# Raw-Bass software-pipelined kernel for a three-layer GCN block plus a linear graph-attention block, with two-graph pairs, split float32r matmuls and hand-placed semaphores

A Trainium2 kernel in raw Bass, reviewed for correctness before it was run.

## The reference

~~~python
import numpy as np
import jax
import jax.numpy as jnp
def _softmax(x, axis=-1):
    return jax.nn.softmax(x, axis=axis)
def _gelu(x):
    return jax.nn.gelu(x, approximate=True)
def _silu(x):
    return jax.nn.silu(x)
def _sigmoid(x):
    return jax.nn.sigmoid(x)
def _layernorm(x, axis=-1, eps=1e-05):
    m = jnp.mean(x, axis=axis, keepdims=True)
    v = jnp.var(x, axis=axis, keepdims=True)
    return (x - m) / jnp.sqrt(v + eps)
def _scatter_add(tgt, idx, src, axis=0):
    return tgt.at[idx].add(src)
def _segment_sum(src, seg, n):
    return jax.ops.segment_sum(src, seg, n)
kernel_name = 'mk_adj_preln_d2_adj_r2_a3d46f'
def setup_inputs(seed: int=0):
    np.random.seed(seed)
    _w = jnp.asarray
    def _rec_inputs():
        import jax
        import jax.numpy as jnp
        _gk = jax.random.key(seed)
        x = -0.0003929 + 0.9999 * jax.random.normal(jax.random.fold_in(_gk, 1), (64, 128, 256), jnp.float32)
        _w = (1.0 + jnp.arange(128, dtype=jnp.float32)) ** (-0.5)
        _w = _w / _w.mean()
        _pij = jnp.clip(0.03125 * _w[:, None] * _w[None, :], 0.0, 1.0)
        _a = jax.random.uniform(jax.random.fold_in(_gk, 2), (64, 128, 128)) < _pij
        _a = jnp.logical_or(_a, jnp.swapaxes(_a, -1, -2))
        _a = jnp.logical_or(_a, jnp.eye(128, dtype=bool))
        _af = _a.astype(jnp.float32)
        _af = _af * jax.random.uniform(jax.random.fold_in(_gk, 3), (64, 128, 128), jnp.float32, 0.05, 1)
        adj = _af
        _nm = jnp.ones((64, 128), dtype=bool)
        nodemask = jnp.where(_nm, 1.0, 0.0).astype(jnp.float32)
        return (x, adj, nodemask)
    x, adj, nodemask = _rec_inputs()
    def _L0_gnn_setup():
        import jax, jax.numpy as jnp
        import numpy as np
        B, N, F_IN, F_HID, F_OUT = (32, 512, 256, 256, 256)
        def _gcn_layer(x, adj, W, b):
            support = jnp.einsum('bnf,fh->bnh', x, W)
            return jnp.einsum('bnm,bmh->bnh', adj, support) + b
        key = jax.random.key(seed)
        ks = jax.random.split(key, 8)
        def xavier(k, fan_in, fan_out):
            bound = float(np.sqrt(6.0 / (fan_in + fan_out)))
            return jax.random.uniform(k, (fan_in, fan_out), jnp.float32, -bound, bound)
        return {'batch_graph': jax.random.normal(ks[0], (B, N, F_IN), jnp.float32), 'adj': jax.random.uniform(ks[1], (B, N, N), jnp.float32), 'W1': xavier(ks[2], F_IN, F_HID), 'b1': jnp.zeros((F_HID,), jnp.float32), 'W2': xavier(ks[3], F_HID, F_HID), 'b2': jnp.zeros((F_HID,), jnp.float32), 'W3': xavier(ks[4], F_HID, F_OUT), 'b3': jnp.zeros((F_OUT,), jnp.float32)}
    _L0_gnn_all = _L0_gnn_setup()
    _L0_gnn_in = {k: v for k, v in _L0_gnn_all.items() if k in ('W1', 'b1', 'W2', 'b2', 'W3', 'b3')}
    del _L0_gnn_all
    def _L1_gnn_setup():
        import jax, jax.numpy as jnp
        import numpy as np
        B, N, IN_DIM, ATT_DIM = (2, 4096, 256, 256)
        key = jax.random.key(seed)
        k1, k2, k3, k4 = jax.random.split(key, 4)
        X = jax.random.normal(k1, (B, N, IN_DIM), dtype=jnp.float32)
        adj = jax.random.uniform(k2, (B, N, N), dtype=jnp.float32)
        mask = jnp.ones((B, N), dtype=jnp.float32)
        Wqk = jax.random.normal(k3, (IN_DIM, 2 * ATT_DIM), dtype=jnp.float32) / np.sqrt(IN_DIM)
        Wv = jax.random.normal(k4, (IN_DIM, IN_DIM), dtype=jnp.float32) / np.sqrt(IN_DIM)
        return {'X': X, 'adj': adj, 'mask': mask, 'Wqk': Wqk, 'Wv': Wv}
    _L1_gnn_all = _L1_gnn_setup()
    _L1_gnn_in = {k: v for k, v in _L1_gnn_all.items() if k in ('Wqk', 'Wv')}
    del _L1_gnn_all
    return {'x': x, 'adj': adj, 'nodemask': nodemask, 'L0_gnn_W1': _L0_gnn_in['W1'], 'L0_gnn_b1': _L0_gnn_in['b1'], 'L0_gnn_W2': _L0_gnn_in['W2'], 'L0_gnn_b2': _L0_gnn_in['b2'], 'L0_gnn_W3': _L0_gnn_in['W3'], 'L0_gnn_b3': _L0_gnn_in['b3'], 'L1_gnn_Wqk': _L1_gnn_in['Wqk'], 'L1_gnn_Wv': _L1_gnn_in['Wv']}
def reference(x, adj, nodemask, L0_gnn_W1, L0_gnn_b1, L0_gnn_W2, L0_gnn_b2, L0_gnn_W3, L0_gnn_b3, L1_gnn_Wqk, L1_gnn_Wv):
    import jax
    import jax.numpy as jnp
    def _L0_gnn_ref(batch_graph, adj, W1, b1, W2, b2, W3, b3):
        import jax, jax.numpy as jnp
        import numpy as np
        B, N, F_IN, F_HID, F_OUT = (32, 512, 256, 256, 256)
        def _gcn_layer(x, adj, W, b):
            support = jnp.einsum('bnf,fh->bnh', x, W)
            return jnp.einsum('bnm,bmh->bnh', adj, support) + b
        x = jax.nn.relu(_gcn_layer(batch_graph, adj, W1, b1))
        x = jax.nn.relu(_gcn_layer(x, adj, W2, b2))
        out = _gcn_layer(x, adj, W3, b3)
        return out
    def _L1_gnn_ref(X, adj, mask, Wqk, Wv):
        import jax, jax.numpy as jnp
        import numpy as np
        B, N, IN_DIM, ATT_DIM = (2, 4096, 256, 256)
        qk = X @ Wqk
        q, k = jnp.split(qk, 2, axis=-1)
        v = X @ Wv
        att_dim = q.shape[-1]
        inv_scale = 1.0 / jnp.sqrt(jnp.float32(att_dim))
        k_m = k * mask[:, :, None]
        agg = jnp.einsum('bij,bjd->bid', adj, k_m)
        w = inv_scale * mask * jnp.einsum('bid,bid->bi', q, agg)
        L = jax.nn.softmax(w, axis=1)[:, :, None] * v
        return L
    h = jnp.maximum(_layernorm(x, axis=-1), 0.0)
    x = x + _L0_gnn_ref(h, adj, L0_gnn_W1, L0_gnn_b1, L0_gnn_W2, L0_gnn_b2, L0_gnn_W3, L0_gnn_b3)
    h = jnp.maximum(_layernorm(x, axis=-1), 0.0)
    x = x + _L1_gnn_ref(h, adj, nodemask, L1_gnn_Wqk, L1_gnn_Wv)
    return x
_drawn_inputs = setup_inputs
def setup_inputs(seed=0):
    import zlib
    import numpy as np
    out = dict(_drawn_inputs(seed))
    spreads = {'L0_gnn_b1': (0.0, 0.1), 'L0_gnn_b2': (0.0, 0.8), 'L0_gnn_b3': (0.0, 2.0)}
    factors = {'L1_gnn_Wqk': 41.095, 'L1_gnn_Wv': 40.999}
    for name, (base, spread) in spreads.items():
        noise = np.random.default_rng([zlib.crc32(name.encode()), seed]).standard_normal(out[name].shape)
        drawn = base * np.exp(spread * noise) if base else spread * noise
        out[name] = jnp.asarray(drawn.astype(out[name].dtype))
    for name, factor in factors.items():
        out[name] = (out[name] * factor).astype(out[name].dtype)
    return out
~~~

## The kernel

A first version; none has passed the check yet.

The kernel runs both residual blocks for 64 graphs, two at a time, as a pipeline six rounds deep over five engines, with a hardware loop for the steady state and unrolled rounds at both ends. Every operand of the `halves` matmuls is split into a float32r high half and low half, and three passes (high·high and the two cross terms) give close to fp32 accuracy. The query and key weights are folded once into `m = Wq·Wkᵀ`, so the attention logit becomes a masked row sum of `h·m·hᵀ`. Buffers rotate in rings of two or four, several stages share a PSUM bank, and monotonic semaphores order every hand-over.

~~~python
from contextlib import ExitStack
import concourse.bass as bass
from concourse import mybir
F32 = mybir.dt.float32
F32R = mybir.dt.float32r
ALU = mybir.AluOpType
ACT = mybir.ActivationFunctionType
P = 128
GB = 2
RING = 4
EPS = 1e-5
D_LN1 = D_ADJT = 0
D_ZT = D_O1 = D_S2 = 1
D_O2 = D_S3 = D_X1 = 2
D_LN2 = D_H2T = D_TT = 3
D_SC = D_SOFTMAX = 4
D_P = D_V = 5
LAST_DELAY = 5
AHEAD = 2
class Pair:
    def __init__(self, i, c):
        self.i, self.c = i, c
    def back(self, n):
        return Pair(self.i, self.c - n)
    def exists(self, pairs):
        return not isinstance(self.i, int) or 0 <= self.c < pairs
    def number(self):
        return self.i * RING + self.c
    def done(self):
        return self.i * RING + (self.c + 1)
    def landed(self):
        return self.i * 16 + 16 * (self.c // RING + 1)
def gnn_kernel(nc, x, adj, mask, W1, b1, W2, b2, W3, b3, Wqk, Wv, out):
    B, N, F = x.shape
    assert N == P and F == 2 * P
    C = F // P
    PAIRS = B // GB
    SCALE = float(F) ** -0.5
    FIRST = D_X1 + RING
    LOOPS = (PAIRS - FIRST - AHEAD) // RING
    TAIL = FIRST + LOOPS * RING
    ROUNDS = PAIRS + LAST_DELAY
    with ExitStack() as ctx:
        def sb(name, shape, dt=F32):
            return ctx.enter_context(nc.sbuf_tensor(name, shape, dt))
        def ring(name, n, shape, dt=F32):
            return [sb(f"{name}{k}", shape, dt) for k in range(n)]
        def bank(name):
            return ctx.enter_context(nc.psum_tensor(name, [P, 512], F32))
        def sem(name):
            return ctx.enter_context(nc.semaphore(name))
        ident = sb("ident", [P, P])
        minus_half = sb("minus_half", [P, GB])
        b1_col = sb("b1_col", [P, C])
        b2_col = sb("b2_col", [P, C])
        b3_all = sb("b3_all", [P, GB, F])
        raw = {k: sb(f"{k}_raw", [P, C, F]) for k in ("w1", "w2", "w3", "wv")}
        qk_raw = sb("qk_raw", [P, C, 2 * F])
        qT = sb("qT", [P, C, F])
        kT = sb("kT", [P, C, F])
        hi = {k: sb(f"{k}_hi", [P, C, F], F32R) for k in ("w1", "w2", "w3", "wv", "m")}
        lo = {k: sb(f"{k}_lo", [P, C, F], F32R) for k in ("w1", "w2", "w3", "wv", "m")}
        x_in = ring("x_in", RING, [P, GB, F])
        adj_in = ring("adj_in", RING, [P, GB, P])
        mask_all = ring("mask_all", RING, [P, GB, P])
        mask_row = ring("mask_row", RING, [GB, P])
        adj_masked = ring("adj_masked", RING, [P, GB, P])
        x_b3 = ring("x_b3", RING, [P, GB, F])
        stats1 = ring("stats1", 2, [P, GB, 6])
        stats2 = ring("stats2", 2, [P, GB, 6])
        mv1 = ring("mv1", 2, [P, GB, 2])
        mv2 = ring("mv2", 2, [P, GB, 2])
        ve1 = ring("ve1", 2, [P, GB])
        ve2 = ring("ve2", 2, [P, GB])
        rstd1 = ring("rstd1", 2, [P, GB])
        rstd2 = ring("rstd2", 2, [P, GB])
        xn = ring("xn", 2, [P, GB, F])
        h_full = ring("h_full", 2, [P, GB, F])
        h_hi = ring("h_hi", 2, [P, GB, F], F32R)
        h_lo = ring("h_lo", 2, [P, GB, F], F32R)
        aT_hi = ring("aT_hi", RING, [P, GB, P], F32R)
        aT_lo = ring("aT_lo", RING, [P, GB, P], F32R)
        zT_hi = ring("zT_hi", 2, [P, C, GB, P], F32R)
        zT_lo = ring("zT_lo", 2, [P, C, GB, P], F32R)
        o1_full = ring("o1_full", 2, [P, C, GB, P])
        o1_hi = ring("o1_hi", 2, [P, C, GB, P], F32R)
        o1_lo = ring("o1_lo", 2, [P, C, GB, P], F32R)
        s2_hi = ring("s2_hi", 2, [P, GB, F], F32R)
        s2_lo = ring("s2_lo", 2, [P, GB, F], F32R)
        o2_full = ring("o2_full", 2, [P, C, GB, P])
        o2_hi = ring("o2_hi", 2, [P, C, GB, P], F32R)
        o2_lo = ring("o2_lo", 2, [P, C, GB, P], F32R)
        s3_hi = ring("s3_hi", 2, [P, GB, F], F32R)
        s3_lo = ring("s3_lo", 2, [P, GB, F], F32R)
        x1 = ring("x1", RING, [P, GB, F])
        x1n = ring("x1n", 2, [P, GB, F])
        h2T_hi = ring("h2T_hi", RING, [P, C, GB, P], F32R)
        h2T_lo = ring("h2T_lo", RING, [P, C, GB, P], F32R)
        tT_hi = ring("tT_hi", 2, [P, C, GB, P], F32R)
        tT_lo = ring("tT_lo", 2, [P, C, GB, P], F32R)
        weighed = ring("weighed", 2, [P, P])
        w_col = ring("w_col", 2, [P, GB])
        w_row = ring("w_row", 2, [GB, P])
        w_max = ring("w_max", 2, [GB, 1])
        w_negmax = ring("w_negmax", 2, [GB, 1])
        e_row = ring("e_row", 2, [GB, P])
        e_sum = ring("e_sum", 2, [GB, 1])
        e_inv = ring("e_inv", 2, [GB, 1])
        p_row = ring("p_row", 2, [GB, P])
        p_col = ring("p_col", 2, [P, GB])
        bank_zT_h2T = bank("bank_zT_h2T")
        bank_o2_s2 = bank("bank_o2_s2")
        bank_sc_x1 = bank("bank_sc_x1")
        bank_aT_tT = bank("bank_aT_tT")
        bank_v = bank("bank_v")
        bank_o1 = bank("bank_o1")
        bank_s3 = bank("bank_s3")
        bank_w = bank("bank_w")
        chunk_first = "p (c g n) -> p c g n"
        graph_first = "p (g f) -> p g f"
        ps_zT = bank_zT_h2T[:, :].rearrange(chunk_first, c=C, g=GB)
        ps_h2T = ps_zT
        ps_o2 = bank_o2_s2[:, :].rearrange(chunk_first, c=C, g=GB)
        ps_s2 = bank_o2_s2[:, :].rearrange(graph_first, g=GB)
        ps_sc = bank_sc_x1[:, 0:GB * P].rearrange(graph_first, g=GB)
        ps_x1 = bank_sc_x1[:, :].rearrange(graph_first, g=GB)
        ps_aT = bank_aT_tT[:, 0:GB * P].rearrange(graph_first, g=GB)
        ps_tT = bank_aT_tT[:, :].rearrange(chunk_first, c=C, g=GB)
        ps_v = bank_v[:, :].rearrange(graph_first, g=GB)
        ps_o1 = bank_o1[:, :].rearrange(chunk_first, c=C, g=GB)
        ps_s3 = bank_s3[:, :].rearrange(graph_first, g=GB)
        ps_wrow = bank_w[0:GB, 0:P]
        ps_pcol = bank_w[:, P:P + GB]
        ps_qT = bank_v[:, :].rearrange("p (c f) -> p c f", c=C)
        ps_kT = bank_o1[:, :].rearrange("p (c f) -> p c f", c=C)
        ps_m = bank_s3[:, :].rearrange("p (c f) -> p c f", c=C)
        weight_loaded = {k: sem(f"{k}_loaded") for k in ("w1", "w2", "w3", "wv", "qk")}
        bias_loaded = sem("bias_loaded")
        ident_zeroed = sem("ident_zeroed")
        const_made = sem("const_made")
        waits_passed = sem("waits_passed")
        weight_hi_made = sem("weight_hi_made")
        weight_lo_made = sem("weight_lo_made")
        qkT_transposed = sem("qkT_transposed")
        qT_copied = sem("qT_copied")
        kT_copied = sem("kT_copied")
        m_multiplied = sem("m_multiplied")
        x_loaded = [sem(f"x_loaded{k}") for k in range(RING)]
        adj_loaded = [sem(f"adj_loaded{k}") for k in range(RING)]
        mask_loaded = [sem(f"mask_loaded{k}") for k in range(RING)]
        row_loaded = [sem(f"row_loaded{k}") for k in range(RING)]
        out_stored = [sem(f"out_stored{k}") for k in range(RING)]
        adj_masked_made = sem("adj_masked_made")
        x_b3_made = sem("x_b3_made")
        stats1_made = sem("stats1_made")
        stats2_made = sem("stats2_made")
        mv1_made = sem("mv1_made")
        mv2_made = sem("mv2_made")
        ve1_made = sem("ve1_made")
        ve2_made = sem("ve2_made")
        rstd1_made = sem("rstd1_made")
        rstd2_made = sem("rstd2_made")
        xn_made = sem("xn_made")
        h_full_made = sem("h_full_made")
        h_hi_made = sem("h_hi_made")
        h_lo_made = sem("h_lo_made")
        aT_done = sem("aT_done")
        aT_hi_made = sem("aT_hi_made")
        aT_lo_made = sem("aT_lo_made")
        zT_done = sem("zT_done")
        zT_hi_made = sem("zT_hi_made")
        zT_lo_made = sem("zT_lo_made")
        o1_done = sem("o1_done")
        o1_full_made = sem("o1_full_made")
        o1_hi_made = sem("o1_hi_made")
        o1_lo_made = sem("o1_lo_made")
        s2_done = sem("s2_done")
        s2_hi_made = sem("s2_hi_made")
        s2_lo_made = sem("s2_lo_made")
        o2_done = sem("o2_done")
        o2_full_made = sem("o2_full_made")
        o2_hi_made = sem("o2_hi_made")
        o2_lo_made = sem("o2_lo_made")
        s3_done = sem("s3_done")
        s3_hi_made = sem("s3_hi_made")
        s3_lo_made = sem("s3_lo_made")
        x1_done = sem("x1_done")
        x1_made = sem("x1_made")
        x1n_made = sem("x1n_made")
        h2T_done = sem("h2T_done")
        h2T_hi_made = sem("h2T_hi_made")
        h2T_lo_made = sem("h2T_lo_made")
        tT_done = sem("tT_done")
        tT_hi_made = sem("tT_hi_made")
        tT_lo_made = sem("tT_lo_made")
        sc_done = sem("sc_done")
        w_col_made = sem("w_col_made")
        w_turned = sem("w_turned")
        w_row_made = sem("w_row_made")
        w_negmax_made = sem("w_negmax_made")
        e_made = sem("e_made")
        e_inv_made = sem("e_inv_made")
        p_row_made = sem("p_row_made")
        p_turned = sem("p_turned")
        p_col_made = sem("p_col_made")
        v_done = sem("v_done")
        out_made = sem("out_made")
        def standing_wait(eng, made, count):
            eng.wait_ge(made, count)
            eng.sem_inc(waits_passed, 1)
        def rounds(eng, one_round):
            for u in range(FIRST):
                one_round(lambda delay: Pair(0, u - delay))
            with eng.Fori(0, LOOPS, 1) as i:
                for j in range(RING):
                    one_round(lambda delay: Pair(i, FIRST + j - delay))
            for u in range(TAIL, ROUNDS):
                one_round(lambda delay: Pair(0, u - delay))
        block = ctx.enter_context(nc.Block())
        @block.sync
        def _(sp):
            def load(p):
                if not p.exists(PAIRS):
                    return
                k, old, first = p.c % RING, p.back(RING), p.number() * GB
                again = old.exists(PAIRS)
                if again:
                    sp.wait_ge(xn_made, old.done())
                    sp.wait_ge(x_b3_made, old.done())
                sp.dma_start(x_in[k][:], x[bass.ds(first, GB)].rearrange("g n f -> n g f")).then_inc(x_loaded[k], 16)
                if again:
                    sp.wait_ge(aT_done, old.done())
                    sp.wait_ge(adj_masked_made, old.done())
                sp.dma_start(adj_in[k][:], adj[bass.ds(first, GB)].rearrange("g n m -> n g m")).then_inc(adj_loaded[k], 16)
                sp.dma_start(mask_all[k][:], mask[bass.ds(first, GB)].partition_broadcast(P)).then_inc(mask_loaded[k], 16)
            def load_row(p):
                if p.exists(PAIRS):
                    k, old = p.c % RING, p.back(RING)
                    if old.exists(PAIRS):
                        sp.wait_ge(w_row_made, old.done())
                    sp.dma_start(mask_row[k][:], mask[bass.ds(p.number() * GB, GB)]).then_inc(row_loaded[k], 16)
            def store(p):
                if p.exists(PAIRS):
                    k = p.c % RING
                    sp.wait_ge(out_made, p.done())
                    sp.dma_start(out[bass.ds(p.number() * GB, GB)].rearrange("g n f -> n g f"), x1[k][:]).then_inc(out_stored[k], 16)
            load(Pair(0, 0))
            sp.dma_start(raw["w1"][:], W1.rearrange("(c f) h -> f c h", f=P)).then_inc(weight_loaded["w1"], 16)
            for k in range(1, AHEAD):
                load(Pair(0, k))
            sp.dma_start(raw["w2"][:], W2.rearrange("(c f) h -> f c h", f=P)).then_inc(weight_loaded["w2"], 16)
            sp.dma_start(raw["w3"][:], W3.rearrange("(c f) h -> f c h", f=P)).then_inc(weight_loaded["w3"], 16)
            sp.dma_start(qk_raw[:], Wqk.rearrange("(c f) d -> f c d", f=P)).then_inc(weight_loaded["qk"], 16)
            sp.dma_start(raw["wv"][:], Wv.rearrange("(c f) d -> f c d", f=P)).then_inc(weight_loaded["wv"], 16)
            def one_round(at):
                load(at(-AHEAD))
                load_row(at(D_ZT))
                store(at(D_V))
            rounds(sp, one_round)
            for k in range(RING):
                sp.wait_ge(out_stored[k], 16 * (PAIRS // RING))
        @block.gpsimd
        def _(pool):
            pool.memset(ident[:], 0.0).then_inc(ident_zeroed, 1)
            pool.memset(minus_half[:], -0.5).then_inc(const_made, 1)
            pool.wait_ge(ident_zeroed, 1)
            pool.affine_select(out=ident[:], in_=ident[:], compare_op=ALU.not_equal, fill=1.0, base=0,
                               pattern=[[-1, P]], channel_multiplier=1).then_inc(const_made, 1)
            pool.wait_ge(const_made, 2)
            def variance_to_rstd(p, mv_made, mv, ve_made, ve, rstd_made, rstd, used):
                if p.exists(PAIRS):
                    k = p.c % 2
                    if p.back(2).exists(PAIRS):
                        pool.wait_ge(used, p.back(2).done())
                    standing_wait(pool, mv_made, p.done())
                    pool.tensor_scalar(ve[k][:], mv[k][:, :, 1], EPS, None, ALU.add).then_inc(ve_made, 1)
                    pool.wait_ge(ve_made, p.done())
                    pool.tensor_tensor(rstd[k][:], ve[k][:], minus_half[:], ALU.pow).then_inc(rstd_made, 1)
            def low_half(p, full_made, full, hi_made, high, low, lo_made):
                if p.exists(PAIRS):
                    k = p.c % 2
                    pool.wait_ge(full_made, p.done())
                    pool.wait_ge(hi_made, p.done())
                    pool.tensor_tensor(low[k][:], full[k][:], high[k][:].bitcast(F32), ALU.subtract).then_inc(lo_made, 1)
            def one_round(at):
                variance_to_rstd(at(D_LN2), mv2_made, mv2, ve2_made, ve2, rstd2_made, rstd2, x1n_made)
                variance_to_rstd(at(D_LN1), mv1_made, mv1, ve1_made, ve1, rstd1_made, rstd1, xn_made)
                p = at(D_LN1)
                if p.exists(PAIRS):
                    k = p.c % RING
                    pool.wait_ge(adj_loaded[k], p.landed())
                    pool.wait_ge(mask_loaded[k], p.landed())
                    if p.back(RING).exists(PAIRS):
                        pool.wait_ge(w_col_made, p.back(RING).done())
                    pool.tensor_tensor(adj_masked[k][:], adj_in[k][:], mask_all[k][:], ALU.mult).then_inc(adj_masked_made, 1)
                low_half(at(D_O2), o2_full_made, o2_full, o2_hi_made, o2_hi, o2_lo, o2_lo_made)
                p = at(D_LN1)
                if p.exists(PAIRS):
                    k = p.c % 2
                    standing_wait(pool, xn_made, p.done())
                    pool.tensor_scalar(h_full[k][:], xn[k][:], 0.0, None, ALU.max).then_inc(h_full_made, 1)
                low_half(at(D_O1), o1_full_made, o1_full, o1_hi_made, o1_hi, o1_lo, o1_lo_made)
                if p.exists(PAIRS):
                    if p.back(2).exists(PAIRS):
                        pool.wait_ge(zT_done, p.back(2).done())
                    low_half(p, h_full_made, h_full, h_hi_made, h_hi, h_lo, h_lo_made)
                    k = p.c % RING
                    pool.wait_ge(x_loaded[k], p.landed())
                    if p.c < RING and isinstance(p.i, int) and p.c == 0:
                        pool.wait_ge(bias_loaded, 64)
                    if p.back(RING).exists(PAIRS):
                        pool.wait_ge(x1_made, p.back(RING).done())
                    pool.tensor_tensor(x_b3[k][:], x_in[k][:], b3_all[:], ALU.add).then_inc(x_b3_made, 1)
            rounds(pool, one_round)
        @block.scalar
        def _(act):
            with nc.allow_non_contiguous_dma(reason="two short bias columns"):
                act.dma_start(b1_col[:], b1.rearrange("(c h) -> h c", h=P)).then_inc(bias_loaded, 16)
                act.dma_start(b2_col[:], b2.rearrange("(c h) -> h c", h=P)).then_inc(bias_loaded, 16)
            for g in range(GB):
                act.dma_start(b3_all[:, g, :], b3.partition_broadcast(P)).then_inc(bias_loaded, 16)
            for name in ("w1", "w2", "w3"):
                act.wait_ge(weight_loaded[name], 16)
                nc.scalar.activation(hi[name][:], raw[name][:], ACT.Copy).then_inc(weight_hi_made, 1)
            act.wait_ge(qkT_transposed, 1)
            nc.scalar.activation(qT[:], ps_qT, ACT.Copy).then_inc(qT_copied, 1)
            act.wait_ge(weight_loaded["wv"], 16)
            nc.scalar.activation(hi["wv"][:], raw["wv"][:], ACT.Copy).then_inc(weight_hi_made, 1)
            act.wait_ge(m_multiplied, 1)
            nc.scalar.activation(hi["m"][:], ps_m, ACT.Copy).then_inc(weight_hi_made, 1)
            act.wait_ge(bias_loaded, 64)
            def high_half(p, done, ps, high, made, n=2):
                if p.exists(PAIRS):
                    act.wait_ge(done, p.done())
                    nc.scalar.activation(high[p.c % n][:], ps, ACT.Copy).then_inc(made, 1)
            def layer_output(p, done, ps, bias, full, full_made, high, hi_made, lo_made):
                if p.exists(PAIRS):
                    k = p.c % 2
                    act.wait_ge(done, p.done())
                    if p.back(2).exists(PAIRS):
                        act.wait_ge(lo_made, p.back(2).done())
                    for c in range(C):
                        last = nc.scalar.activation(full[k][:, c], ps[:, c], ACT.Relu, bias=bias[:, c:c + 1])
                    last.then_inc(full_made, 1)
                    act.wait_ge(full_made, p.done())
                    nc.scalar.activation(high[k][:], full[k][:], ACT.Copy).then_inc(hi_made, 1)
            def one_round(at):
                high_half(at(D_ZT), zT_done, ps_zT, zT_hi, zT_hi_made)
                layer_output(at(D_O2), o2_done, ps_o2, b2_col, o2_full, o2_full_made, o2_hi, o2_hi_made, o2_lo_made)
                p = at(D_P)
                if p.exists(PAIRS):
                    k = p.c % 2
                    act.wait_ge(p_turned, p.done())
                    nc.scalar.activation(p_col[k][:], ps_pcol, ACT.Copy).then_inc(p_col_made, 1)
                high_half(at(D_ADJT), aT_done, ps_aT, aT_hi, aT_hi_made, RING)
                layer_output(at(D_O1), o1_done, ps_o1, b1_col, o1_full, o1_full_made, o1_hi, o1_hi_made, o1_lo_made)
                p = at(D_LN1)
                if p.exists(PAIRS):
                    k = p.c % 2
                    act.wait_ge(xn_made, p.done())
                    if p.back(2).exists(PAIRS):
                        act.wait_ge(zT_done, p.back(2).done())
                        act.wait_ge(h_lo_made, p.back(2).done())
                    nc.scalar.activation(h_hi[k][:], xn[k][:], ACT.Relu).then_inc(h_hi_made, 1)
                high_half(at(D_S3), s3_done, ps_s3, s3_hi, s3_hi_made)
                p = at(D_SOFTMAX)
                if p.exists(PAIRS):
                    k = p.c % 2
                    act.wait_ge(w_row_made, p.done())
                    nc.scalar.activation(w_negmax[k][:], w_max[k][:], ACT.Copy, scale=-1.0).then_inc(w_negmax_made, 1)
                    act.wait_ge(w_negmax_made, p.done())
                    nc.scalar.activation(e_row[k][:], w_row[k][:], ACT.Exp, bias=w_negmax[k][:, 0:1],
                                         accum_out=e_sum[k][:, 0:1]).then_inc(e_made, 1)
                p = at(D_H2T)
                if p.exists(PAIRS):
                    act.wait_ge(h2T_done, p.done())
                    nc.scalar.activation(h2T_hi[p.c % RING][:], ps_h2T, ACT.Relu).then_inc(h2T_hi_made, 1)
                p = at(D_SOFTMAX)
                if p.exists(PAIRS):
                    k = p.c % 2
                    act.wait_ge(e_inv_made, p.done())
                    nc.scalar.activation(p_row[k][:], e_row[k][:], ACT.Copy, scale=e_inv[k][:, 0:1]).then_inc(p_row_made, 1)
                high_half(at(D_S2), s2_done, ps_s2, s2_hi, s2_hi_made)
                high_half(at(D_TT), tT_done, ps_tT, tT_hi, tT_hi_made)
            rounds(act, one_round)
        @block.vector
        def _(dve):
            for n, name in enumerate(("w1", "w2", "w3")):
                dve.wait_ge(weight_hi_made, n + 1)
                nc.vector.tensor_tensor(lo[name][:], raw[name][:], hi[name][:].bitcast(F32), ALU.subtract).then_inc(weight_lo_made, 1)
            dve.wait_ge(qkT_transposed, 2)
            nc.vector.tensor_copy(kT[:], ps_kT).then_inc(kT_copied, 1)
            dve.wait_ge(weight_hi_made, 4)
            nc.vector.tensor_tensor(lo["wv"][:], raw["wv"][:], hi["wv"][:].bitcast(F32), ALU.subtract).then_inc(weight_lo_made, 1)
            dve.wait_ge(weight_hi_made, 5)
            nc.vector.tensor_tensor(lo["m"][:], ps_m, hi["m"][:].bitcast(F32), ALU.subtract).then_inc(weight_lo_made, 1)
            def low_half(p, hi_made, ps, high, low, made, n=2):
                if p.exists(PAIRS):
                    k = p.c % n
                    dve.wait_ge(hi_made, p.done())
                    nc.vector.tensor_tensor(low[k][:], ps, high[k][:].bitcast(F32), ALU.subtract).then_inc(made, 1)
            def statistics(k, p, src, stats, stats_made, mv, mv_made):
                for g in range(GB):
                    last = nc.vector.bn_stats(stats[k][:, g, :], src[:, g, :])
                last.then_inc(stats_made, 1)
                standing_wait(dve, stats_made, p.done())
                for g in range(GB):
                    last = nc.vector.bn_aggr(mv[k][:, g, :], stats[k][:, g, :])
                last.then_inc(mv_made, 1)
            def normalise(k, dst, src, mv, rstd, made):
                for g in range(GB):
                    last = nc.vector.tensor_scalar(dst[:, g, :], src[:, g, :], mv[k][:, g, 0:1], rstd[k][:, g:g + 1],
                                                   ALU.subtract, ALU.mult)
                last.then_inc(made, 1)
            def one_round(at):
                p = at(D_LN1)
                if p.exists(PAIRS):
                    dve.wait_ge(x_loaded[p.c % RING], p.landed())
                    statistics(p.c % 2, p, x_in[p.c % RING], stats1, stats1_made, mv1, mv1_made)
                p = at(D_LN2)
                if p.exists(PAIRS):
                    dve.wait_ge(rstd2_made, p.done())
                    if p.back(2).exists(PAIRS):
                        dve.wait_ge(h2T_done, p.back(2).done())
                    normalise(p.c % 2, x1n[p.c % 2], x1[p.c % RING], mv2, rstd2, x1n_made)
                low_half(at(D_ZT), zT_hi_made, ps_zT, zT_hi, zT_lo, zT_lo_made)
                p = at(D_SC)
                if p.exists(PAIRS):
                    k = p.c % 2
                    dve.wait_ge(sc_done, p.done())
                    dve.wait_ge(adj_masked_made, p.done())
                    for g in range(GB):
                        last = nc.vector.tensor_tensor_reduce(
                            out=weighed[g][:], in0=ps_sc[:, g, :], in1=adj_masked[p.c % RING][:, g, :], scale=1.0,
                            scalar=0.0, op0=ALU.mult, op1=ALU.add, accum_out=w_col[k][:, g:g + 1])
                    last.then_inc(w_col_made, 1)
                low_half(at(D_ADJT), aT_hi_made, ps_aT, aT_hi, aT_lo, aT_lo_made, RING)
                p = at(D_LN1)
                if p.exists(PAIRS):
                    k = p.c % 2
                    dve.wait_ge(rstd1_made, p.done())
                    if p.back(2).exists(PAIRS):
                        dve.wait_ge(h_hi_made, p.back(2).done())
                        dve.wait_ge(h_full_made, p.back(2).done())
                    normalise(k, xn[k], x_in[p.c % RING], mv1, rstd1, xn_made)
                p = at(D_V)
                if p.exists(PAIRS):
                    dve.wait_ge(v_done, p.done())
                    dve.wait_ge(p_col_made, p.done())
                    for g in range(GB):
                        xg = x1[p.c % RING][:, g, :]
                        last = nc.vector.scalar_tensor_tensor(out=xg, in0=ps_v[:, g, :], scalar=p_col[p.c % 2][:, g:g + 1],
                                                              in1=xg, op0=ALU.mult, op1=ALU.add)
                    last.then_inc(out_made, 1)
                p = at(D_SOFTMAX)
                if p.exists(PAIRS):
                    k = p.c % 2
                    dve.wait_ge(w_turned, p.done())
                    standing_wait(dve, row_loaded[p.c % RING], p.landed())
                    nc.vector.tensor_tensor_reduce(
                        out=w_row[k][:], in0=ps_wrow, in1=mask_row[p.c % RING][:], scale=SCALE, scalar=-3.4e38,
                        op0=ALU.mult, op1=ALU.max, accum_out=w_max[k][:, 0:1]).then_inc(w_row_made, 1)
                low_half(at(D_S3), s3_hi_made, ps_s3, s3_hi, s3_lo, s3_lo_made)
                if p.exists(PAIRS):
                    k = p.c % 2
                    dve.wait_ge(e_made, p.done())
                    nc.vector.reciprocal(e_inv[k][:], e_sum[k][:]).then_inc(e_inv_made, 1)
                p = at(D_H2T)
                if p.exists(PAIRS):
                    k = p.c % RING
                    dve.wait_ge(h2T_hi_made, p.done())
                    nc.vector.scalar_tensor_tensor(out=h2T_lo[k][:], in0=ps_h2T, scalar=0.0, in1=h2T_hi[k][:].bitcast(F32),
                                                   op0=ALU.max, op1=ALU.subtract).then_inc(h2T_lo_made, 1)
                low_half(at(D_S2), s2_hi_made, ps_s2, s2_hi, s2_lo, s2_lo_made)
                p = at(D_X1)
                if p.exists(PAIRS):
                    k = p.c % RING
                    dve.wait_ge(x1_done, p.done())
                    dve.wait_ge(x_b3_made, p.done())
                    if p.back(RING).exists(PAIRS):
                        dve.wait_ge(out_stored[k], p.back(RING).landed())
                    nc.vector.tensor_tensor(x1[k][:], ps_x1, x_b3[k][:], ALU.add).then_inc(x1_made, 1)
                    dve.wait_ge(x1_made, p.done())
                    statistics(p.c % 2, p, x1[k], stats2, stats2_made, mv2, mv2_made)
                low_half(at(D_TT), tT_hi_made, ps_tT, tT_hi, tT_lo, tT_lo_made)
            rounds(dve, one_round)
        @block.tensor
        def _(pe):
            pe.wait_ge(const_made, 2)
            pe.wait_ge(weight_loaded["qk"], 16)
            for part, (ps, off) in enumerate(((ps_qT, 0), (ps_kT, F))):
                for d in range(C):
                    for f in range(C):
                        last = nc.tensor.transpose(ps[:, d, f * P:(f + 1) * P],
                                                   qk_raw[:, f, off + d * P:off + (d + 1) * P], ident[:])
                last.then_inc(qkT_transposed, 1)
            pe.wait_ge(qT_copied, 1)
            pe.wait_ge(kT_copied, 1)
            for f in range(C):
                for d in range(C):
                    last = nc.tensor.matmul(ps_m[:, f, :], qT[:, d, f * P:(f + 1) * P], kT[:, d, :],
                                            start=d == 0, stop=d == C - 1)
            last.then_inc(m_multiplied, 1)
            pe.wait_ge(weight_lo_made, 5)
            def halves(terms, new_is_left, new_lo_made, done):
                def emit(passes, first, final):
                    n = 0
                    for t, (o, lh, ll, rh, rl) in enumerate(terms):
                        for which in passes:
                            left = ll if which == "left_lo" else lh
                            right = rl if which == "right_lo" else rh
                            n += 1
                            last = nc.tensor.matmul(o, left, right, start=first and n == 1,
                                                    stop=final and n == len(terms) * len(passes), skip_group_check=True)
                    return last
                if new_is_left:
                    emit(("hi", "right_lo"), True, False)
                    pe.wait_ge(*new_lo_made)
                    emit(("left_lo",), False, True).then_inc(done, 1)
                else:
                    emit(("hi", "left_lo"), True, False)
                    pe.wait_ge(*new_lo_made)
                    emit(("right_lo",), False, True).then_inc(done, 1)
            def cut(t, c):
                return t[:, c * P:(c + 1) * P]
            def one_round(at):
                p = at(D_ZT)
                if p.exists(PAIRS):
                    k, r = p.c % 2, p.c % RING
                    pe.wait_ge(h_hi_made, p.done())
                    pe.wait_ge(aT_hi_made, p.done())
                    pe.wait_ge(aT_lo_made, p.done())
                    if p.back(D_H2T - D_ZT + 1).exists(PAIRS):
                        pe.wait_ge(h2T_lo_made, p.back(D_H2T - D_ZT + 1).done())
                    halves([(ps_zT[:, c, g], cut(h_hi[k][:, g], c), cut(h_lo[k][:, g], c), aT_hi[r][:, g], aT_lo[r][:, g])
                            for g in range(GB) for c in range(C)], True, (h_lo_made, p.done()), zT_done)
                p = at(D_O2)
                if p.exists(PAIRS):
                    k, r = p.c % 2, p.c % RING
                    pe.wait_ge(s2_hi_made, p.done())
                    pe.wait_ge(s2_lo_made, p.done())
                    halves([(ps_o2[:, c, g], cut(s2_hi[k][:, g], c), cut(s2_lo[k][:, g], c), aT_hi[r][:, g], aT_lo[r][:, g])
                            for g in range(GB) for c in range(C)], True, (s2_lo_made, p.done()), o2_done)
                p = at(D_SC)
                if p.exists(PAIRS):
                    k, r = p.c % 2, p.c % RING
                    pe.wait_ge(tT_hi_made, p.done())
                    if p.back(-(D_SC - D_X1 - 1)).exists(PAIRS):
                        pe.wait_ge(x1_made, p.back(-(D_SC - D_X1 - 1)).done())
                    halves([(ps_sc[:, g], tT_hi[k][:, c, g], tT_lo[k][:, c, g], h2T_hi[r][:, c, g], h2T_lo[r][:, c, g])
                            for g in range(GB) for c in range(C)], True, (tT_lo_made, p.done()), sc_done)
                p = at(D_P)
                if p.exists(PAIRS):
                    standing_wait(pe, p_row_made, p.done())
                    nc.tensor.transpose(ps_pcol, p_row[p.c % 2][:], ident[0:GB, 0:GB]).then_inc(p_turned, 1)
                p = at(D_ADJT)
                if p.exists(PAIRS):
                    r = p.c % RING
                    pe.wait_ge(adj_loaded[r], p.landed())
                    if p.back(D_TT + 1).exists(PAIRS):
                        pe.wait_ge(tT_lo_made, p.back(D_TT + 1).done())
                    for g in range(GB):
                        last = nc.tensor.transpose(ps_aT[:, g], adj_in[r][:, g], ident[:])
                    last.then_inc(aT_done, 1)
                p = at(D_V)
                if p.exists(PAIRS):
                    r = p.c % RING
                    if p.back(1).exists(PAIRS):
                        pe.wait_ge(out_made, p.back(1).done())
                    halves([(ps_v[:, g], h2T_hi[r][:, c, g], h2T_lo[r][:, c, g], hi["wv"][:, c], lo["wv"][:, c])
                            for g in range(GB) for c in range(C)], True, (h2T_lo_made, p.done()), v_done)
                p = at(D_O1)
                if p.exists(PAIRS):
                    k = p.c % 2
                    pe.wait_ge(zT_hi_made, p.done())
                    if p.back(1).exists(PAIRS):
                        pe.wait_ge(o1_full_made, p.back(1).done())
                    halves([(ps_o1[:, h], cut(hi["w1"][:, c], h), cut(lo["w1"][:, c], h), zT_hi[k][:, c], zT_lo[k][:, c])
                            for h in range(C) for c in range(C)], False, (zT_lo_made, p.done()), o1_done)
                p = at(D_S3)
                if p.exists(PAIRS):
                    k = p.c % 2
                    pe.wait_ge(o2_hi_made, p.done())
                    if p.back(1).exists(PAIRS):
                        pe.wait_ge(s3_lo_made, p.back(1).done())
                    halves([(ps_s3[:, g], o2_hi[k][:, c, g], o2_lo[k][:, c, g], hi["w3"][:, c], lo["w3"][:, c])
                            for g in range(GB) for c in range(C)], True, (o2_lo_made, p.done()), s3_done)
                p = at(D_SOFTMAX)
                if p.exists(PAIRS):
                    pe.wait_ge(w_col_made, p.done())
                    if p.back(1).exists(PAIRS):
                        pe.wait_ge(p_col_made, p.back(1).done())
                    nc.tensor.matmul(ps_wrow, w_col[p.c % 2][:], ident[:], start=True, stop=True).then_inc(w_turned, 1)
                p = at(D_H2T)
                if p.exists(PAIRS):
                    pe.wait_ge(x1n_made, p.done())
                    if p.back(-(D_H2T - D_ZT)).exists(PAIRS):
                        pe.wait_ge(zT_lo_made, p.back(-(D_H2T - D_ZT)).done())
                    for g in range(GB):
                        for c in range(C):
                            last = nc.tensor.transpose(ps_h2T[:, c, g], cut(x1n[p.c % 2][:, g], c), ident[:])
                    last.then_inc(h2T_done, 1)
                p = at(D_S2)
                if p.exists(PAIRS):
                    k = p.c % 2
                    pe.wait_ge(o1_hi_made, p.done())
                    if p.back(1).exists(PAIRS):
                        pe.wait_ge(o2_full_made, p.back(1).done())
                    halves([(ps_s2[:, g], o1_hi[k][:, c, g], o1_lo[k][:, c, g], hi["w2"][:, c], lo["w2"][:, c])
                            for g in range(GB) for c in range(C)], True, (o1_lo_made, p.done()), s2_done)
                p = at(D_X1)
                if p.exists(PAIRS):
                    k, r = p.c % 2, p.c % RING
                    pe.wait_ge(s3_hi_made, p.done())
                    if p.back(D_SC - D_X1).exists(PAIRS):
                        pe.wait_ge(w_col_made, p.back(D_SC - D_X1).done())
                    halves([(ps_x1[:, g], aT_hi[r][:, g], aT_lo[r][:, g], s3_hi[k][:, g], s3_lo[k][:, g])
                            for g in range(GB)], False, (s3_lo_made, p.done()), x1_done)
                p = at(D_TT)
                if p.exists(PAIRS):
                    k, r = p.c % 2, p.c % RING
                    pe.wait_ge(h2T_hi_made, p.done())
                    if p.back(-(D_TT - D_ADJT)).exists(PAIRS):
                        pe.wait_ge(aT_lo_made, p.back(-(D_TT - D_ADJT)).done())
                    halves([(ps_tT[:, e], cut(hi["m"][:, c], e), cut(lo["m"][:, c], e), h2T_hi[r][:, c], h2T_lo[r][:, c])
                            for e in range(C) for c in range(C)], False, (h2T_lo_made, p.done()), tT_done)
            rounds(pe, one_round)
_INS = ["x", "adj", "nodemask", "L0_gnn_W1", "L0_gnn_b1", "L0_gnn_W2", "L0_gnn_b2", "L0_gnn_W3", "L0_gnn_b3",
        "L1_gnn_Wqk", "L1_gnn_Wv"]
def kernel(**inputs):
    import numpy as np
    import concourse.bacc as bacc
    from concourse.bass_utils import run_bass_kernel_spmd
    nc = bacc.Bacc("TRN2", target_bir_lowering=False, num_devices=1)
    arrays, args = {}, []
    for name in _INS:
        a = np.ascontiguousarray(inputs[name])
        arrays[f"in_{name}"] = a
        args.append(nc.dram_tensor(f"in_{name}", a.shape, mybir.dt.from_np(a.dtype), kind="ExternalInput").ap())
    result = nc.dram_tensor("out_0", arrays["in_x"].shape, F32, kind="ExternalOutput").ap()
    gnn_kernel(nc, *args, result)
    r = run_bass_kernel_spmd(nc, [arrays], core_ids=[0])
    return r.results[0]["out_0"]
~~~

## The check

The check is the build for the chip, then a run in the instruction-level simulator with its race detector on. The run must end, and the outputs must be finite and agree with the reference within bounds. The ways it can end:

A. it passes
B. a data race: two accesses to the same memory (SBUF, PSUM or DRAM) that nothing orders, a PSUM bank conflict among them
C. a semaphore race: a wait that different increments can meet, or an increment or clear that is not ordered with a wait and can change what the wait sees
D. deadlock or hang: instructions wait on each other for ever, whether the build finds the cycle, the simulator stops, or the run times out
E. NaN or inf turns up in an output or on the way
F. wrong values: finite, but they differ from the reference by more than the check allows
G. a read of memory that was never written or still holds another tile's data, or an access out of bounds
H. the build refuses the kernel: no space, an operand or instruction that the hardware rules do not allow, or a check of the builder such as low-precision accumulation
I. the chip stops the program with an error

## The review, before the run

**Trip counts.** `PAIRS=32`, `FIRST=6`, `LOOPS=(32-6-2)//4=6`, `TAIL=30`, `ROUNDS=37`. Loads cover pairs 0 and 1 before the rounds, 2–7 in the head, and 8 to 20+11=31 in the loop. The last V runs in round 36 on pair 31. Inside the loop `exists` is always true. The smallest back-references at i=0 are x1 `back(RING)`=0 and V `back(1)`=0, so no wait target goes below a real count. `landed()` gives 16·(number//4+1) per slot, and the final wait of 16·8 matches eight stores per slot.

**Deadlock.** Write u for the round. The tightest chain is Pool's `adj_masked(u)`, which waits for `w_col_made(u-4)`. DVE makes that in the same round after `sc_done`, which is third in PE's order and needs only round u-1 results. `o2_lo` then feeds S3, and `xn(u)` feeds `h_full` before `o1_lo` feeds S2. `aT_hi(u)` precedes `o1_hi` on ACT, and PE issues ADJT before O1. `w_row`, `e_made`, `e_inv` and `p_row` alternate between DVE and ACT in matching order. No cycle was found. SP's store of u-5 holds back only loads needed about three rounds later.

**Shared PSUM banks** are where pipeline ends usually break.
- `bank_zT_h2T`: ZT waits for `h2T_lo_made` three pairs back, and H2T waits for `zT_lo_made` two ahead. In the tail, TT has already waited for the preceding `h2T_lo`.
- `bank_aT_tT`: ADJT waits for `tT_lo`, and TT waits for `aT_lo`. In the tail, SC has waited for both halves of the preceding tT.
- `bank_sc_x1`: in round 3, X1(1) has neither guard, because SC(-1) and `w_col(-1)` do not exist. H2T(0) earlier in that round waits for `x1n_made(0)`, which follows the read of x1(0). In round 35, SC(31) has no x1 guard, but PE waited for `w_col(30)` in round 34.
- `bank_w`: wrow waits for the last `p_col_made`. The next pcol waits for `p_row_made`, which follows the wrow read.
- ACT and DVE do not read one result in PSUM together: each `low_half` on PSUM waits for the high half.

**Accumulation bits.** Only the first matmul of each bank's group has `start`. By the Trainium skill's PSUM page that clears the whole bank in the written quadrants, so the other column ranges overwrite first and then accumulate. All `halves` outputs span 128 partitions.

**SBUF rings.**
- `x_in` is reloaded after `xn_made` and `x_b3_made`; `adj_in` after `aT_done` and `adj_masked_made`.
- `x1` is rewritten after `out_stored`.
- `h_full` has no direct guard on `h_lo(u-2)`. Pool's earlier wait for `o2_full(u-2)` implies it through ZT.
- `p_col` reuse is ordered through `out_made`, which V waits for.
- Same-engine reads after writes (`ve`, `stats`, `o1_full`, `w_negmax`, `x1`) each have a wait.

**Semaphores.** Each compute counter has one incrementing engine. Loads and stores use one semaphore per slot with one transfer in flight. `bias_loaded` is waited for only at its total, 64. `waits_passed` has several incrementers but no waiter.

**Space and shapes.** SBUF use is about 182 KiB per partition, under the usable size on the Trainium skill's SBUF page. PSUM uses exactly eight banks. There are about 90 semaphores. No DVE instruction has two PSUM inputs, and Pool touches no PSUM.

**Numerics.** Logits reach the order of a thousand. Three-pass products leave errors near 1e-3, and the row maximum is subtracted before `Exp`. The layouts of zT, o1, s2, o2, x1, tT and sc match the reference.

**Least trust:** Pool writing float32r low halves (`pool.tensor_tensor(low[k][:], ...)`) and its `ALU.pow`, which rest on builder rules not visible here. Next come the implied orderings at the pipeline ends.

A 56%, B 12%, C 5%, D 5%, E 3%, F 7%, G 2%, H 9%, I 1%.

Forecast: A

## The result

The version passed the check.

## Why

The pass shows that the build accepted the kernel, that the race detector raised nothing that failed the check, and that the outputs were finite and within bounds. No run with a part left out is shown, so which line carries the result follows from reading the code.

**Pipeline ends of the shared banks.** The steady rounds have direct guards. The head and tail rely on other waits when `exists` turns a guard off.
- `bank_zT_h2T`, head: ZT(1) in round 2 has no `h2T_lo_made` guard. O1(0) in round 1 already made PE wait for `zT_lo_made(0)`, inside `halves`.
- `bank_zT_h2T`, tail: H2T(30) in round 33 has no `zT_lo_made` guard. TT(29) waited for `h2T_lo_made(29)` in round 32.
- `bank_aT_tT`: ADJT(1) follows ZT(0) in round 1, which waits for `aT_lo_made(0)`. In round 32, SC(28) waits for `tT_lo_made(28)` before TT(29) writes.
- `bank_sc_x1`: X1(1) in round 3 follows H2T(0), whose `x1n_made(0)` comes after `x1_made(0)`. SC(31) in round 35 follows the `w_col_made(30)` wait in round 34.

These orders come from where the stages stand in each engine's round, so a moved stage calls for the check to be made again.

**Banks with one stage or a simple pair.** For `bank_o2_s2`, O2 waits for `s2_hi_made` and `s2_lo_made`, and S2 waits for `o2_full_made` of the pair before. `bank_v`, `bank_o1` and `bank_s3` first hold qT, kT and m. PE waits for `qT_copied`, `kT_copied` and `weight_lo_made` 5 before any round.

**Accumulation.** In `emit`, `start=first and n == 1` clears the bank once. The last pass returns to every slice after all slices have been started. A `start` on each slice's first term would have cleared the bits of earlier slices, so their last pass would overwrite the sum: finite, wrong values.

**Two-deep operand rings.** `high_half` has no explicit wait for the old reader. `zT_hi(p)` replaces `zT_hi(p-2)`, which O1(p-2) read in round p-1. The wait on `zT_done(p)`, from round p+1, covers it because PE finishes matmuls in program order, as the Trainium skill's page "TensorE: Matmul & The Clock Gate" states. The same argument covers s2, s3, tT and both high halves of o1 and o2. The four-deep aT and h2T rings are last read two rounds before their slot is rewritten.

**Same-engine reuse.** `weighed[g]` is rewritten each round without its own guard, but DVE waits for `w_turned`, which follows `w_col_made`. `mv1` is rewritten after DVE waited for `zT_hi_made` of the pair two back, which lies downstream of the `xn` that read it.

**Counts.** Six head rounds, six trips of four, and seven tail rounds make 37. `number()`, `done()` and `landed()` use the same formula in and out of the loop. `TAIL` is computed from `LOOPS`, so a smaller `LOOPS` only unrolls more rounds, while 7 trips would load pairs past 31, because `exists` is always true inside the loop.

**Numerics.** m[f,j] is the sum over d of Wq[f,d]·Wk[j,d], so tT and sc give q·k per node pair. The mask enters through `mask_all` on columns and `mask_row` on the logit.

The evidence does not settle the error margin, how much the low halves contribute, or what the `waits_passed` increment is for, since nothing waits on it.

## On a chip

The simulator does not show how a chip rounds float32r writes or evaluates `ALU.pow` on Pool, and nothing shown covers either. The hardware accuracy of `Exp`, on logits that the large weight factors make steep, is also not run.

## The review in hindsight

The forecast was right. The deciding step was to go past the steady-state guards and ask, for the head and tail, what replaces a guard that `exists` switches off. The answers for round 3, round 34 and the last H2T and TT rounds hold line by line.

The review has real gaps. Its list of banks leaves out `bank_o2_s2`, and it says nothing of the setup use of `bank_v`, `bank_o1` and `bank_s3`. It does not treat the heads of `bank_zT_h2T` and `bank_aT_tT`, where ZT(1) and ADJT(1) have no direct guard. Its ring list skips zT, s2, s3 and tT, whose high halves are rewritten without a direct guard on the old reader. All of these close from the code, so the letter does not change, but a closed list would have justified more than 56%.

Its least-trusted place, Pool writing float32r and `ALU.pow`, was accepted by the build and gave values within bounds.

## What to carry to other kernels

In a software pipeline whose guards are conditional on a neighbour existing, list every shared bank and ring and find, for the first and last rounds, the earlier wait that replaces each missing guard. For a ring with no explicit guard against an old reader that is a compute instruction, check whether the signal that starts the new write is attached to a later compute instruction of the reader's own engine, and whether that engine finishes in order. When several accumulating outputs in disjoint columns share a PSUM bank and its quadrants and are all revisited in a later pass, only the first matmul of that set may carry the clearing flag.
